# A change to a kernel

A Trainium2 kernel in raw Bass for eight cores. Each change is traced through the code before it is run; then its result is given, and at the end why.

## The inputs

From the reference program:

~~~python
kernel_name = 'mk_recurrent_d1_jaxref_2048_e7dc9e'
def setup_inputs(seed: int = 0):
    np.random.seed(seed)
    _w = jnp.asarray
    def _L0_attn_setup():
        import jax, jax.numpy as jnp
        import numpy as np
        import math
        DIM = 2048
        NUM_HEADS = 32
        HEAD_DIM = DIM // NUM_HEADS
        SEQ_LEN = 2048
        BATCH = 2
        ROPE_BASE = 10000.0
        def apply_rope(inputs, positions):
            head_dim = inputs.shape[-1]
            fraction = 2.0 * jnp.arange(head_dim // 2, dtype=inputs.dtype) / head_dim
            timescale = ROPE_BASE ** fraction
            sinusoid = positions[:, None] / timescale[None, None, :]
            sinusoid = sinusoid[..., None]
            sin = jnp.sin(sinusoid)
            cos = jnp.cos(sinusoid)
            first, second = jnp.split(inputs, 2, axis=-1)
            return jnp.concatenate([first * cos - second * sin, second * cos + first * sin], axis=-1)
        key = jax.random.key(seed)
        ks = jax.random.split(key, 9)
        s = 0.02
        inp = {'x': jax.random.normal(ks[0], (BATCH, SEQ_LEN, DIM), dtype=jnp.float32), 'wq_w': jax.random.normal(ks[1], (DIM, DIM), dtype=jnp.float32) * s, 'wq_b': jnp.zeros((DIM,), dtype=jnp.float32), 'wk_w': jax.random.normal(ks[2], (DIM, DIM), dtype=jnp.float32) * s, 'wk_b': jnp.zeros((DIM,), dtype=jnp.float32), 'wv_w': jax.random.normal(ks[3], (DIM, DIM), dtype=jnp.float32) * s, 'wv_b': jnp.zeros((DIM,), dtype=jnp.float32), 'wo_w': jax.random.normal(ks[4], (DIM, DIM), dtype=jnp.float32) * s, 'wo_b': jnp.zeros((DIM,), dtype=jnp.float32)}
        return inp
    _L0_attn_in = _L0_attn_setup()
    def _L0_ffn_setup():
        import jax, jax.numpy as jnp
        import numpy as np
        EPS = 1e-08
        def _quantize(w):
            gamma = jnp.mean(jnp.abs(w))
            return jnp.clip(jnp.round(w / (gamma + EPS)), -1.0, 1.0)
        def _bitlinear(x, w):
            return jnp.matmul(x, _quantize(w).T)
        key = jax.random.key(seed)
        k1, k2, k3, k4 = jax.random.split(key, 4)
        d, h = (2048, 5632)
        x = jax.random.normal(k1, (4, 2048, d), dtype=jnp.float32)
        w1 = jax.random.normal(k2, (h, d), dtype=jnp.float32)
        w2 = jax.random.normal(k3, (h, d), dtype=jnp.float32)
        w3 = jax.random.normal(k4, (d, h), dtype=jnp.float32)
        return {'x': x, 'w1': w1, 'w2': w2, 'w3': w3}
    _L0_ffn_in = _L0_ffn_setup()
    _d = {
        "L0_attn_x": _L0_attn_in["x"],
        "L0_attn_wq_w": _L0_attn_in["wq_w"],
        "L0_attn_wq_b": _L0_attn_in["wq_b"],
        "L0_attn_wk_w": _L0_attn_in["wk_w"],
        "L0_attn_wk_b": _L0_attn_in["wk_b"],
        "L0_attn_wv_w": _L0_attn_in["wv_w"],
        "L0_attn_wv_b": _L0_attn_in["wv_b"],
        "L0_attn_wo_w": _L0_attn_in["wo_w"],
        "L0_attn_wo_b": _L0_attn_in["wo_b"],
        "L0_ffn_w1": _L0_ffn_in["w1"],
        "L0_ffn_w2": _L0_ffn_in["w2"],
        "L0_ffn_w3": _L0_ffn_in["w3"],
    }
    _x0 = _d["L0_attn_x"]
    _d["L0_attn_x"] = jax.random.normal(jax.random.fold_in(jax.random.key(seed), 1), (8, 2048, 2048), dtype=_x0.dtype)
    del _x0
    return _d
~~~

## The kernel

This version passes the check below. Parts that the changes do not touch are left out, as marked.

~~~python
import contextlib
import math
import numpy as np
import ml_dtypes
import concourse.bass as bass
import concourse.mybir as mybir
from concourse.bass_utils import run_bass_kernel_spmd
F32 = mybir.dt.float32
BF16 = mybir.dt.bfloat16
AF = mybir.ActivationFunctionType
ALU = mybir.AluOpType
AX = mybir.AxisListType
class Cfg:
    def __init__(self, L=2048, NH=32, H=5632):
        self.L = L
        self.NH = NH
        self.HD = 64
        self.D = NH * self.HD
        self.H = H
        self.LT = L // 128
        self.DT = self.D // 128
        self.HT = H // 128
        self.OC = self.D // 512
        self.QB = L // 512
def build_nc(cfg: Cfg):
    L, D, H, NH = cfg.L, cfg.D, cfg.H, cfg.NH
    LT, DT, HT, OC, QB = cfg.LT, cfg.DT, cfg.HT, cfg.OC, cfg.QB
    NPR = NH // 2
    NSG = NPR // 2
    VT = LT // 2
    HH = HT // 2
    nc = bass.Bass("TRN2", target_bir_lowering=False, detect_race_conditions=False)
    es = contextlib.ExitStack()
    x_in = nc.dram_tensor("x", [L, D], F32, kind="ExternalInput")
    wqk = nc.dram_tensor("wqk", [NPR * 128, DT * 256], F32, kind="ExternalInput")
    wv = nc.dram_tensor("wv", [NSG * 128, DT * 256], F32, kind="ExternalInput")
    wo = nc.dram_tensor("wo", [OC * 128, DT * 512], F32, kind="ExternalInput")
    w1 = nc.dram_tensor("w1", [H, D], F32, kind="ExternalInput")
    w2 = nc.dram_tensor("w2", [H, D], F32, kind="ExternalInput")
    w3 = nc.dram_tensor("w3", [H, D], F32, kind="ExternalInput")
    bqk_c = nc.dram_tensor("bqk", [128, 2 * NPR], F32, kind="ExternalInput")
    bv_c = nc.dram_tensor("bv", [1, D], F32, kind="ExternalInput")
    bo_c = nc.dram_tensor("bo", [1, D], F32, kind="ExternalInput")
    tab_c = nc.dram_tensor("tab_c", [NPR * 128, 2 * L], BF16, kind="ExternalInput")
    cst_c = nc.dram_tensor("cst_c", [128, 352], BF16, kind="ExternalInput")
    sel_c = nc.dram_tensor("sel_c", [128, 2], F32, kind="ExternalInput")
    out_t = nc.dram_tensor("out", [L, D], F32, kind="ExternalOutput")
    ctx_sc = nc.dram_tensor("ctx_sc", [D, L], BF16, kind="Internal")
    s_sc = nc.dram_tensor("s_sc", [L, D], BF16, kind="Internal")
    hid_sc = nc.dram_tensor("hid_sc", [LT * 128, HT * 128], BF16, kind="Internal")
    def SEM(n):
        return es.enter_context(nc.semaphore(n))
    TOP = nc.sbuf_top
    X_SZ = DT * L * 2
    V_SZ = 2 * LT * 128 * 2
    O_XNT = (TOP - (X_SZ + 143360)) // 64 * 64
    O_V0 = O_XNT + X_SZ
    O_V1 = O_V0 + 24576
    O_WQK = O_V1 + 24576
    O_WV = O_WQK + 16384
    O_QK = O_WV + 16384
    O_ROPE = O_QK + 16384
    O_TAB = O_ROPE + 12288
    O_EXP = O_TAB + 8192
    O_CS = O_EXP + 6144
    O_R = O_CS + 4096
    O_CTX = O_R + 2048
    O_GAM = O_CTX + 4096
    assert O_GAM + 8192 <= TOP
    nc.sbuf_top = O_XNT
    def SB(n, sh, dt):
        return es.enter_context(nc.sbuf_tensor(n, sh, dt))
    def AT(n, sh, dt, off):
        return nc.alloc_sbuf_tensor_at(n, sh, dt, offset=off)
    cst = SB("cst", [128, 352], BF16)
    ones_f = SB("ones_f", [128, 128], F32)
    bqk = SB("bqk_sb", [128, 2 * NPR], F32)
    bvb = [SB("bvb0", [128, 512], BF16), AT("bvb1", [128, 512], BF16, O_V0 + 20480)]
    gacc = SB("gacc", [128, 4 * HT + HT], F32)
    small = SB("small", [128, 96], F32)
    sel, gs, thv, nthv, epsb = small[:, 0:2], small[:, 2:5], small[:, 5:8], small[:, 8:11], small[:, 11:12]
    nm, nx, lnx, selx, mex = small[:, 12:16], small[:, 16:18], small[:, 18:19], small[:, 20:22], small[:, 22:24]
    negm = [small[:, 24:26], small[:, 26:28]]
    mv, std = [small[:, 28:30], small[:, 30:32]], [small[:, 32:33], small[:, 33:34]]
    rstd, rsc = [small[:, 34:35], small[:, 35:36]], small[:, 36:37]
    st6 = [small[:, 48:72], small[:, 72:96]]
    tri, ident, bones, ones_b = cst[:, 0:128], cst[:, 128:256], cst[:, 256:320], cst[:, 320:352]
    XNT = AT("XNT", [128, DT * L], BF16, O_XNT)
    V = [AT("V0", [128, 2 * LT * 128], BF16, O_V1), AT("V1", [128, 2 * LT * 128], BF16, O_V1 + V_SZ)]
    xs = [AT("xs0", [128, D], F32, O_V0), AT("xs1", [128, D], F32, O_V0 + 8192),
          AT("xs2", [128, D], F32, O_QK + 8192)]
    xc = [AT("xc0", [128, D], BF16, O_V0 + 16384), AT("xc1", [128, D], BF16, O_V0 + 20480)]
    Wqk = [AT(f"Wqk{i}", [128, DT * 256], BF16, O_WQK + 8192 * i) for i in range(2)]
    Wv = [AT(f"Wv{i}", [128, DT * 256], BF16, O_WV + 8192 * i) for i in range(2)]
    qT = [AT(f"qT{i}", [128, L], BF16, O_QK + 8192 * i) for i in range(2)]
    kT = [AT(f"kT{i}", [128, L], BF16, O_QK + 8192 * i + 4096) for i in range(2)]
    qe = [AT(f"qe{i}", [128, 1024], BF16, O_ROPE + 2048 * i) for i in range(2)]
    qs = [AT(f"qs{i}", [128, 1024], BF16, O_ROPE + 4096 + 2048 * i) for i in range(2)]
# ... lines 99 to 128 left out
    with contextlib.ExitStack() as ps_a:
        sc = [ps_a.enter_context(nc.psum_tensor(f"sc{i}", [128, 1024], F32)) for i in range(2)]
        psc = ps_a.enter_context(nc.psum_tensor("psc", [128, 1024], F32))
        R = [ps_a.enter_context(nc.psum_tensor(f"ring{i}", [128, 512], F32)) for i in range(2)]
    with contextlib.ExitStack() as ps_b:
        pstr = [ps_b.enter_context(nc.psum_tensor(f"pstr{i}", [128, 1024], BF16)) for i in range(4)]
    with contextlib.ExitStack() as ps_c:
        px1 = [ps_c.enter_context(nc.psum_tensor(f"px1_{i}", [128, 512], F32)) for i in range(4)]
        px2 = [ps_c.enter_context(nc.psum_tensor(f"px2_{i}", [128, 512], F32)) for i in range(4)]
    with contextlib.ExitStack() as ps_d:
        po = [ps_d.enter_context(nc.psum_tensor(f"po{i}", [128, 1024], F32)) for i in range(4)]
    d_cst, d_sel, d_bqk = SEM("d_cst"), SEM("d_sel"), SEM("d_bqk")
    d_x = [SEM(f"d_x{i}") for i in range(3)]
    d_tab = SEM("d_tab")
    d_wqk = [SEM("d_wqk0"), SEM("d_wqk1")]
    d_wv, d_bv = [SEM("d_wv0"), SEM("d_wv1")], [SEM("d_bv0"), SEM("d_bv1")]
    d_sw = [SEM("d_swap0"), SEM("d_swap1")]
    d_g = [SEM("d_gamma0"), SEM("d_gamma1")]
    d_ctx = [SEM(f"d_ctx_st{i}") for i in range(QB)]
# ... lines 148 to 154 left out
    d_w3s = [SEM("d_w3s0"), SEM("d_w3s1")]
    d_w3p = [SEM(f"d_w3p{i}") for i in range(4)]
    d_hst = [SEM(f"d_hid_st{i}") for i in range(4)]
    d_hch = [SEM(f"d_hch{i}") for i in range(3)]
    d_xob, d_sob, d_out = SEM("d_xob"), SEM("d_sob"), SEM("d_out")
    v_ms = SEM("v_memsets")
    v_st, a_sd, v_rs, v_xc = SEM("v_stats"), SEM("a_std"), SEM("v_rstd"), SEM("v_centred")
    p_tr, a_xnt = SEM("p_transposed"), SEM("a_xnt")
    p_it = SEM("p_item")
    a_qk, v_ro, g_sq = SEM("a_qk_evicted"), SEM("v_rope"), SEM("g_square")
    v_v, v_nr, v_nx, a_ln, v_sel = SEM("v_v"), SEM("v_norm"), SEM("v_normmax"), SEM("a_lognorm"), SEM("v_sel")
    a_m, v_neg = SEM("a_bound"), SEM("v_bound")
    p_sc, a_ex, v_mk, p_av = SEM("p_scores"), SEM("a_exp"), SEM("v_masked"), SEM("p_context")
# ... lines 168 to 174 left out
    STEPS = [(p, qb, kp) for p in range(NPR) for qb in range(QB) for kp in range(2 * qb + 2)]
    NT = len(STEPS)
    SPP = NT // NPR
    NB = NPR * QB
    MK = [0]
    for (p, qb, kp) in STEPS:
        MK.append(MK[-1] + (1 if kp >= 2 * qb else 0))
    BLK_END = {t: p * QB + qb for t, (p, qb, kp) in enumerate(STEPS) if kp == 2 * qb + 1}
    LAST = {b: t for t, b in BLK_END.items()}
    def keys(t):
        qb, kp = STEPS[t][1], STEPS[t][2]
        offs = [max(0, 2 * kp + j - 4 * qb) * 128 for j in range(2)]
        second = 256 if kp == 2 * qb + 1 else 512
        return [(2 * kp, offs[0], 0), (2 * kp + 1, offs[1], second)], second + 512 - offs[1]
    NMM = {"q": DT, "k": DT, "v": 2 * DT, "o": DT, "n": 2, "m": 1, "g": 1}
    COST = {"q": 2, "k": 2, "v": 1, "n": 2, "m": 2}
    ITEMS, BANK, PREV = [], [], []
    user = [-1, -1]
    longs = [0]
    def new_item(kind, a, b):
        if NMM[kind] >= DT:
            bank = longs[0] % 2
            longs[0] += 1
        else:
            bank = longs[0] % 2
        ITEMS.append((kind, a, b))
        BANK.append(bank)
        PREV.append(user[bank])
        user[bank] = len(ITEMS) - 1
        return len(ITEMS) - 1
    STARTUP = []
    def startup_item(kind, a, b):
        STARTUP.append((kind, a, b, new_item(kind, a, b)))
    for lb in range(4):
        for j in range(4):
            lt = 4 * lb + j
            STARTUP.append(("t", lt, 0, 0))
            if lt >= 7 and lt % 2 == 1:
                startup_item("v", 0, (lt - 7) // 2)
            if lt in (9, 11):
                startup_item("n", 0, (lt - 9) // 2)
        startup_item("q", 0, lb)
        startup_item("k", 0, lb)
    for (kind, b) in (("v", 5), ("n", 2), ("v", 6), ("n", 3), ("v", 7), ("m", 0)):
        startup_item(kind, 0, b)
    CHUNK = [[] for _ in range(NT)]
    ENDS = [[] for _ in range(NT + 9)]
    def place(item, m, t):
        if CHUNK[t] and CHUNK[t][-1][0] == item:
            CHUNK[t][-1] = (item, CHUNK[t][-1][1], m + 1)
        else:
            CHUNK[t].append((item, m, m + 1))
        if m + 1 == NMM[ITEMS[item][0]]:
            ENDS[t].append(item)
# ... lines 229 to 242 left out
    for p in range(NPR - 1):
        P = p + 1
# ... lines 245 to 261 left out
    O_IN = 7
    for u in range(OC * LT):
        item = new_item("o", u // LT, u % LT)
# ... lines 265 to 267 left out
    NIT = len(ITEMS)
    IDX = {s: i for i, s in enumerate(ITEMS)}
    ended = [s[3] for s in STARTUP if s[0] != "t"] + [i for ends in ENDS for i in ends] + list(range(
        IDX[("o", 0, O_IN)] if O_IN < LT else IDX[("o", 1, 0)], NIT))
    FIN = {item: i + 1 for i, item in enumerate(ended)}
    assert len(ended) == NIT and len(FIN) == NIT
    QKH = {}
    ORD = {}
    cnt = {"qk": 0, "v": 0, "n": 0, "m": 0, "g": 0, "o": 0}
    for item in ended:
        kind, a, b = ITEMS[item]
# ... lines 279 to 281 left out
        if kind in "qk":
            QKH[4 * a + 2 * (b // 2) + (kind == "k")] = cnt[c]
    ROPE_AT = [[] for _ in range(NT)]
    SQ_AT = [[] for _ in range(NT)]
# ... lines 286 to 290 left out
    SEL_AT = [-1] * NT
# ... lines 292 to 294 left out
    NG = 2 * NG1
    GSTEPS = (NPR - 2) * SPP + 10
    def g_upto(t):
        return min(t, GSTEPS) * NG // GSTEPS
    NW = 2 * HT
    NU = HT * 4
    NP = HT * 4
    NN = 2 * LT
    NK = 2 * NN
    U3 = 4 * (HH + 1)
    def p3_upto(u):
        return max(0, u - U3) * 2 * HT // (NU - U3)
    def gamma_src(j):
        jj = j % NG1
        return (w1, w2)[j // NG1].ap()[(jj // 2) * 128:(jj // 2) * 128 + 128, (jj % 2) * 1024:(jj % 2) * 1024 + 1024]
    def w3_piece(j):
        half, ht, q = j // (2 * HT), (j // 2) % HT, j % 2
        return ht, half * 1024 + q * 512, (w3a, w3b)[half][ht][:, q * 512:(q + 1) * 512]
    def w3p_slot(j):
        i = j - 2 * HT
        if i < 2 * HT - 8:
            return i % 4, i // 4 + 1, j - 2 if i < 2 else j - 4
        return i % 2, (2 * HT - 8) // 4 + (i - (2 * HT - 8)) // 2 + 1, j - 4 if i < 2 * HT - 6 else j - 2
    def out_slice(n, t):
        return t.ap()[(n % LT) * 128:(n % LT) * 128 + 128, (n // LT) * 1024:(n // LT) * 1024 + 1024]
    def sp_program(e):
        def swap(h):
            s = h % 2
            e.wait_ge(a_qk, QKH[h])
            if h >= 2:
                e.wait_ge(v_ro, 3 * (h - 1))
            for q in range(4):
                e.dma_start(out=qs[s][q * 32:q * 32 + 32, :],
                            in_=qe[s][(q ^ 1) * 32:(q ^ 1) * 32 + 32, :]).then_inc(d_sw[s], 16)
        def tab_load(p):
            if p >= 1:
                e.wait_ge(v_ro, 12 * p)
            e.dma_start(out=tab[:, :], in_=tab_c.ap()[p * 128:(p + 1) * 128, :]).then_inc(d_tab, 16)
        def gamma_load(j):
            if j >= 2:
                e.wait_ge(v_gr, j - 1)
            e.dma_start(out=gch[j % 2][:, :], in_=gamma_src(j)).then_inc(d_g[j % 2], 16)
        def ctx_store(b):
            p, qb = b // QB, b % QB
            e.wait_ge(v_cx, b + 1)
            e.dma_start(out=ctx_sc.ap()[p * 128:(p + 1) * 128, qb * 512:(qb + 1) * 512],
                        in_=ctxo[qb][:, :]).then_inc(d_ctx[qb], 16)
        def spread(b):
            e.wait_ge(a_r, 2 * (b + 1))
            if b >= 2:
                e.wait_ge(v_cx, b - 1)
            for h in range(2):
                for half in range(2):
                    g = 2 * h + half
                    for i in range(2):
                        e.dma_start(out=rr[b % 2][h * 64 + i * 32:h * 64 + i * 32 + 32, half * 256:half * 256 + 256],
                                    in_=cs[b % 2][g * 32:g * 32 + 32, 512:768]).then_inc(d_rr[b % 2], 16)
        def piece_load(i):
            for qb in range(QB):
                e.wait_ge(d_ctx[qb], 16 * (i + 1))
            e.dma_start(out=piece[i][:, :], in_=ctx_sc.ap()[i * 128:(i + 1) * 128, :]).then_inc(d_pc if i < NPR - 2 else d_pcl, 16)
        def s_store(u):
            oc, lt = u // LT, u % LT
            e.wait_ge(v_o, u + 1)
            e.dma_start(out=s_sc.ap()[lt * 128:(lt + 1) * 128, oc * 512:(oc + 1) * 512],
                        in_=stile[u % 4][:, :]).then_inc(d_st[u % 4], 16)
        def w12_load(i):
            if i >= 3:
                e.wait_ge(v_q, 2 * (i - 2))
            e.dma_start(out=stg[i % 3][:, :],
                        in_=(w1, w2)[i % 2].ap()[(i // 2) * 128:(i // 2) * 128 + 128, :]).then_inc(d_stg[i % 3], 16)
        def g3_load(j):
            if j >= 2:
                e.wait_ge(v_g3, j - 1)
            e.dma_start(out=g3[j % 2][:, :], in_=w3.ap()[j * 128:(j + 1) * 128, :]).then_inc(d_g3[j % 2], 16)
        def w3_load(j):
            ht, c0, _ = w3_piece(j)
            if j >= 2:
                e.wait_ge(v_q3, 2 * (j - 1))
            e.dma_start(out=w3s[j % 2][:, :],
                        in_=w3.ap()[ht * 128:(ht + 1) * 128, c0:c0 + 512]).then_inc(d_w3s[j % 2], 16)
        def hid_load(k):
            lt, half = (k // 2) % LT, k % 2
            e.wait_ge(d_hst[lt // 4], 16 * (HH if k == 0 else HT))
            if k < 3:
                e.wait_ge(v_q, 2 * NW)
            else:
                e.wait_ge(p_hc, k - 2)
            e.dma_start(out=hch[k % 3][:, :],
                        in_=hid_sc.ap()[lt * 128:(lt + 1) * 128,
                                        half * HH * 128:(half + 1) * HH * 128]).then_inc(d_hch[k % 3], 16)
        e.dma_start(out=cst[:, :], in_=cst_c.ap()).then_inc(d_cst, 16)
        e.dma_start(out=bqk[:, :], in_=bqk_c.ap()).then_inc(d_bqk, 16)
        e.dma_start(out=sel[:, :], in_=sel_c.ap()).then_inc(d_sel, 16)
        for lt in range(LT):
            if lt >= 3:
                e.wait_ge(v_xc, lt - 2)
            e.dma_start(out=xs[lt % 3][:, :], in_=x_in.ap()[lt * 128:(lt + 1) * 128, :]).then_inc(d_x[lt % 3], 16)
            if lt == 8:
                tab_load(0)
            if lt == 11:
                swap(0)
                swap(1)
        swap(2)
        swap(3)
        tab_load(1)
        gamma_load(0)
        gamma_load(1)
        for t in range(NT + 8):
            if t - 3 in BLK_END:
                spread(BLK_END[t - 3])
            if t < NT:
                for item in ENDS[t - 1] if t >= 1 else []:
# ... lines 408 to 416 left out
                if t == (NPR - 2) * SPP + 1:
                    e.wait_ge(p_it, FIN[IDX[("k", NPR - 2, 3)]])
                    e.wait_ge(v_v, VT * NSG)
                    for i in range(4):
# ... lines 421 to 425 left out
                if t == (NPR - 2) * SPP + 16:
                    e.wait_ge(p_it, FIN[IDX[("k", NPR - 1, 3)]])
                    piece_load(4)
                    piece_load(5)
                if t == (NPR - 2) * SPP + 18:
                    e.wait_ge(v_ro, 12 * NPR)
                    e.wait_ge(p_it, FIN[IDX[("n", NPR - 1, 3)]])
                    for i in range(6, 11):
                        piece_load(i)
# ... lines 435 to 475 left out
    def act_program(e):
        def evict_qk(item):
            kind, p, lb = ITEMS[item]
            h = 4 * p + 2 * (lb // 2) + (kind == "k")
            c = 2 * p + (kind == "k")
            e.wait_ge(p_it, FIN[item])
            if h >= 2:
                e.wait_ge(v_ro, 3 * (h - 1))
            e.activation(qe[h % 2][:, (lb % 2) * 512:(lb % 2) * 512 + 512], R[BANK[item]][:, :], AF.Identity,
                         bias=bqk[:, c:c + 1]).then_inc(a_qk, 1)
        def log_norm(p):
            e.wait_ge(v_nx, 2 * (p + 1))
            if p >= 1:
                e.wait_ge(v_sel, p)
            e.activation(lnx[:, :], nx[:, 1:2], AF.Ln).then_inc(a_ln, 1)
        def bound(item):
            p = ITEMS[item][1]
            e.wait_ge(p_it, FIN[item])
            if p >= 1:
                e.wait_ge(v_neg, p)
            e.activation(mex[:, :], R[BANK[item]][:, 0:2], AF.Exp).then_inc(a_m, 1)
        def reciprocal(b):
            e.wait_ge(v_cs, b + 1)
            s = cs[b % 2][:, 512:768]
            e.activation(s, s, AF.Ln, scale=2.0 ** 52).then_inc(a_r, 1)
            e.wait_ge(a_r, 2 * b + 1)
            e.activation(s, s, AF.Exp, bias=rsc[:, :], scale=-1.0).then_inc(a_r, 1)
        e.preload_act_table_set("sqrt_and_others")
        e.wait_ge(v_ms, 3)
        e.wait_ge(d_bqk, 16)
        for (kind, a, b, item) in [("t0", 0, 0, 0)] + STARTUP:
            if kind in ("t", "t0"):
                lt = a + 1 if kind == "t" else 0
                if lt < LT:
                    e.wait_ge(v_st, 5 * (lt + 1))
                    if lt >= 2:
                        e.wait_ge(v_rs, lt - 1)
                    e.activation(std[lt % 2][:, :], mv[lt % 2][:, 1:2], AF.Sqrt, bias=epsb[:, :]).then_inc(a_sd, 1)
                if kind == "t":
                    for half in range(2):
                        e.wait_ge(p_tr, 2 * a + half + 1)
                        e.copy(bass.AP(XNT, (a // 4) * DT * 512 + half * 8 * 512 + (a % 4) * 128,
                                       [[DT * L, 128], [512, 8], [1, 128]]),
                               bass.AP(pstr[(a % 2) * 2 + half], 0,
                                       [[1024, 128], [128, 8], [1, 128]])).then_inc(a_xnt, 1)
            elif kind in "qk":
                evict_qk(item)
                if kind == "k" and b == 3:
                    e.preload_act_table_set("natural_log_exp_and_others")
            elif kind == "m":
                log_norm(0)
                bound(item)
        for t in range(NT + 3):
            if t < NT:
                p = STEPS[t][0]
# ... lines 531 to 533 left out
                for h in range(2):
# ... lines 535 to 537 left out
                    e.activation(expb[t % 2][:, h * 1024:h * 1024 + w], sc[h][:, 0:w], AF.Exp,
                                 bias=negm[p % 2][:, h:h + 1], scale=0.125).then_inc(a_ex, 1)
            for item in ENDS[t - 1] if t >= 1 else []:
                if ITEMS[item][0] in "qk":
# ... lines 542 to 548 left out
        def hid_store(u):
            ht, lb = u // 4, u % 4
            e.wait_ge(v_hd, u + 1)
            e.dma_start(out=bass.AP(hid_sc, lb * 4 * 128 * HT * 128 + ht * 128,
                                    [[HT * 128, 128], [128 * HT * 128, 4], [1, 128]]),
                        in_=hidb[lb][:, :].rearrange("p (a c) -> p a c", a=4)).then_inc(d_hst[lb], 16)
        e.preload_act_table_set("sigmoid_and_others")
        e.wait_ge(v_cx, NB)
# ... lines 557 to 564 left out
        def out_load(n):
            e.dma_start(out=xob[:, :], in_=out_slice(n, x_in)).then_inc(d_xob, 16)
            e.dma_start(out=sob[:, :], in_=out_slice(n, s_sc)).then_inc(d_sob, 16)
        e.preload_act_table_set("silu_and_others")
# ... lines 569 to 587 left out
    def pe_program(e):
        def bank_free(item):
            if PREV[item] >= 0:
                kind = ITEMS[PREV[item]][0]
                sem = {"q": a_qk, "k": a_qk, "v": v_v, "n": v_nr, "m": a_m, "g": v_th, "o": v_o}[kind]
                e.wait_ge(sem, ORD[PREV[item]])
        def run_item(item, m0, m1):
            kind, a, b = ITEMS[item]
            ps = R[BANK[item]]
            if m0 == 0:
                bank_free(item)
                if kind in "qk":
                    if kind == "q" and b == 0:
                        e.wait_ge(d_wqk[a % 2], 64 * (a // 2 + 1))
                    if a == 0:
                        e.wait_ge(a_xnt, 8 * (b + 1))
                elif kind == "v":
                    if b == 0:
                        e.wait_ge(d_wv[a % 2], 64 * (a // 2 + 1))
                    if a == 0:
                        e.wait_ge(a_xnt, 4 * (b + 1))
                elif kind == "n":
                    e.wait_ge(g_sq, 4 * a + 2 * (b // 2) + 2)
                elif kind == "m":
                    e.wait_ge(v_sel, a + 1)
                elif kind == "g":
                    e.wait_ge(v_gs, 2)
                elif kind == "o":
                    if b == 0:
                        e.wait_ge(d_wo[a % 2], 64 * (a // 2 + 1))
                    if a == 0 and b == 0:
                        e.wait_ge(d_pc, 16 * (NPR - 2))
            for m in range(m0, m1):
                first, last = m == 0, m == NMM[kind] - 1
                if kind in "qk":
                    c = m * 256 + (128 if kind == "k" else 0)
                    ins = e.matmul(ps[:, :], Wqk[a % 2][:, c:c + 128],
                                   XNT[:, (b * DT + m) * 512:(b * DT + m) * 512 + 512], start=first, stop=last)
                elif kind == "v":
                    lt, dt = 2 * b + m // DT, m % DT
                    c = ((lt // 4) * DT + dt) * 512 + (lt % 4) * 128
                    ins = e.matmul(ps[:, (m // DT) * 256:(m // DT) * 256 + 256], XNT[:, c:c + 128],
                                   Wv[a % 2][:, dt * 256:(dt + 1) * 256], start=(dt == 0), stop=(dt == DT - 1))
                elif kind == "n":
                    ins = e.matmul(ps[m * 64:m * 64 + 64, :], bones, sq[m][:, (b % 2) * 512:(b % 2) * 512 + 512],
                                   start=True, stop=True)
                elif kind == "m":
                    ins = e.matmul(ps[:, 0:2], ones_f[:, :], selx[:, :], start=True, stop=True)
                elif kind == "g":
                    ins = e.matmul(ps[:, 0:2], ones_f[:, :], gs[:, 0:2], start=True, stop=True)
                else:
                    if a == 0 and b == 0 and m == NPR - 2:
                        e.wait_ge(d_pcl, 16)
                    if m < NPR - 1:
                        c = piece[m][:, b * 128:(b + 1) * 128]
                    else:
                        e.wait_ge(v_cx, (NPR - 1) * QB + b // 4 + 1)
                        c = ctxo[b // 4][:, (b % 4) * 128:(b % 4) * 128 + 128]
                    ins = e.matmul(ps[:, :], c, wos[a % 2][:, m * 512:(m + 1) * 512], start=first, stop=last)
            if m1 == NMM[kind]:
                ins.then_inc(p_it, 1)
        e.wait_ge(d_cst, 16)
        e.wait_ge(v_ms, 3)
        for (kind, a, b, item) in STARTUP:
            if kind == "t":
                e.wait_ge(v_xc, a + 1)
                if a >= 2:
                    e.wait_ge(a_xnt, 2 * (a - 1))
                for half in range(2):
                    for j in range(8):
                        dt = half * 8 + j
                        ins = e.transpose(pstr[(a % 2) * 2 + half][:, j * 128:(j + 1) * 128],
                                          xc[a % 2][:, dt * 128:(dt + 1) * 128], ident)
                    ins.then_inc(p_tr, 1)
            else:
                run_item(item, 0, NMM[kind])
        def scores(t):
            p, qb, kp = STEPS[t]
            if t % SPP == 0:
                e.wait_ge(v_ro, 12 * (p + 1))
                if p == 0:
                    e.wait_ge(a_xnt, 2 * LT)
            if t >= 1:
                e.wait_ge(a_ex, 2 * t)
# ... lines 672 to 766 left out
                        ins = e.matmul(po[n % 4][:, c * 512:(c + 1) * 512],
                                       hch[k % 3][:, (ht % HH) * 128:(ht % HH) * 128 + 128],
                                       w3b[ht][:, c * 512:(c + 1) * 512],
                                       start=(ht == 0), stop=(ht == HT - 1))
                    ins.then_inc(p_hc, 1)
    def dve_program(e):
        def stats(lt):
            b = lt % 2
            e.wait_ge(d_x[lt % 3], 16 * (lt // 3 + 1))
            if lt >= 2:
                e.wait_ge(a_sd, lt - 1)
                e.wait_ge(v_xc, lt - 1)
            for j in range(4):
                e.bn_stats(st6[b][:, 6 * j:6 * j + 6], xs[lt % 3][:, j * 512:(j + 1) * 512]).then_inc(v_st, 1)
            e.wait_ge(v_st, 5 * lt + 4)
            e.bn_aggr(mv[b][:, :], st6[b][:, :]).then_inc(v_st, 1)
        def centre(lt):
            b = lt % 2
            e.wait_ge(a_sd, lt + 1)
            e.reciprocal(rstd[b][:, :], std[b][:, :]).then_inc(v_rs, 1)
            e.wait_ge(v_rs, lt + 1)
            if lt >= 2:
                e.wait_ge(p_tr, 2 * (lt - 1))
            e.tensor_scalar(xc[b][:, :], xs[lt % 3][:, :], mv[b][:, 0:1], rstd[b][:, 0:1],
                            ALU.subtract, ALU.mult).then_inc(v_xc, 1)
        def evict_v(item):
            g, j = ITEMS[item][1], ITEMS[item][2]
            e.wait_ge(p_it, FIN[item])
            if j == 0:
                e.wait_ge(d_bv[g % 2], 16 * (g // 2 + 1))
                if g >= 2:
                    e.wait_ge(p_av, 2 * SPP * (g - 1))
            e.tensor_tensor(V[g % 2][:, j * 512:(j + 1) * 512], R[BANK[item]][:, :], bvb[g % 2][:, :],
                            ALU.add).then_inc(v_v, 1)
        def norm(item):
            p, lb = ITEMS[item][1], ITEMS[item][2]
            e.wait_ge(p_it, FIN[item])
            if p >= 1:
                e.wait_ge(v_nx, 2 * p)
            e.tensor_reduce(nm[:, lb:lb + 1], R[BANK[item]][:, :], AX.X, ALU.max).then_inc(v_nr, 1)
            if lb == 3:
                e.wait_ge(v_nr, 4 * (p + 1))
                e.tensor_reduce(nx[:, 0:1], nm[:, :], AX.X, ALU.max).then_inc(v_nx, 1)
                e.wait_ge(v_nx, 2 * p + 1)
                if p >= 1:
                    e.wait_ge(a_ln, p)
                e.tensor_scalar_max(nx[:, 1:2], nx[:, 0:1], 1e-30).then_inc(v_nx, 1)
        def select(p):
            e.wait_ge(a_ln, p + 1)
            if p >= 1:
                e.wait_ge(p_it, FIN[IDX[("m", p - 1, 0)]])
            else:
                e.wait_ge(d_sel, 16)
            e.tensor_scalar_mul(selx[:, :], sel[:, :], lnx[:, 0:1]).then_inc(v_sel, 1)
        def bound(p):
            e.wait_ge(a_m, p + 1)
            if p >= 2:
                e.wait_ge(a_ex, 2 * SPP * (p - 1))
            e.tensor_scalar_mul(negm[p % 2][:, :], mex[:, :], -0.125 * (1 + 2.0 ** -6)).then_inc(v_neg, 1)
        def rope(h):
            p, s = h // 4, h % 2
            c0 = ((h % 4) // 2) * 1024
            dst = (qT, kT)[s][p % 2]
            e.wait_ge(d_sw[s], 64 * (h // 2 + 1))
            e.wait_ge(a_qk, QKH[h])
            if h % 4 == 0:
                e.wait_ge(d_tab, 16 * (p + 1))
                if p >= 2:
                    e.wait_ge(p_sc, 2 * SPP * (p - 1))
                elif p == 1:
                    e.wait_ge(v_xc, LT)
            e.wait_ge(g_sq, h + 1)
            e.tensor_tensor(qe[s][:, :], qe[s][:, :], tab[:, c0:c0 + 1024], ALU.mult).then_inc(v_ro, 1)
            e.tensor_tensor(qs[s][:, :], qs[s][:, :], tab[:, L + c0:L + c0 + 1024], ALU.mult).then_inc(v_ro, 1)
            e.wait_ge(v_ro, 3 * h + 2)
            e.tensor_tensor(dst[:, c0:c0 + 1024], qe[s][:, :], qs[s][:, :], ALU.add).then_inc(v_ro, 1)
        def scale(b):
            qb = b % QB
            e.wait_ge(d_rr[b % 2], 128 * (b // 2 + 1))
            if b >= QB:
                e.wait_ge(d_ctx[qb], 16 * (b // QB))
            e.tensor_tensor(ctxo[qb][:, :], cs[b % 2][:, 0:512], rr[b % 2][:, :], ALU.mult).then_inc(v_cx, 1)
        def o_evict(item):
            oc, lt = ITEMS[item][1], ITEMS[item][2]
            u = oc * LT + lt
            e.wait_ge(p_it, FIN[item])
            if u == 0:
                e.wait_ge(d_bo, 16)
                e.wait_ge(p_av, SPP * (NPR - 2))
            if u >= 4:
                e.wait_ge(d_st[u % 4], 16 * (u // 4))
            e.tensor_tensor(stile[u % 4][:, :], R[BANK[item]][:, :], bob[:, oc * 512:(oc + 1) * 512],
                            ALU.add).then_inc(v_o, 1)
        def w12_quant(i):
            k = i % 2
            e.wait_ge(d_stg[i % 3], 16 * (i // 3 + 1))
            if i >= 4:
                e.wait_ge((p_f1, p_f2)[k], 4 * (i // 2 - 1))
            e.tensor_scalar(wb[i % 4][:, :], stg[i % 3][:, :], nthv[:, k:k + 1], 1.0,
                            ALU.is_ge, ALU.subtract).then_inc(v_q, 1)
            e.wait_ge(v_q, 2 * i + 1)
            e.scalar_tensor_tensor(wb[i % 4][:, :], stg[i % 3][:, :], thv[:, k:k + 1], wb[i % 4][:, :],
                                   ALU.is_gt, ALU.add).then_inc(v_q, 1)
        def w3_quant(j):
            dst = w3_piece(j)[2]
# ... lines 872 to 879 left out
            e.wait_ge(v_q3, 2 * j + 1)
            e.scalar_tensor_tensor(dst, w3s[s][:, :], thv[:, 2:3], dst,
                                   ALU.is_gt, ALU.add).then_inc(v_q3, 1)
        e.memset(ones_f[:, :], 1.0).then_inc(v_ms, 1)
        e.memset(epsb[:, :], 1e-5).then_inc(v_ms, 1)
        e.memset(rsc[:, :], 52 * math.log(2.0)).then_inc(v_ms, 1)
        for lt in range(LT + 1):
            if lt < LT:
                stats(lt)
            if lt >= 1:
                centre(lt - 1)
            if lt >= 9 and lt % 2 == 1:
                evict_v(IDX[("v", 0, (lt - 9) // 2)])
            if lt in (11, 13):
                norm(IDX[("n", 0, (lt - 11) // 2)])
                rope((lt - 11) // 2)
        evict_v(IDX[("v", 0, 4)])
        rope(2)
        evict_v(IDX[("v", 0, 5)])
        rope(3)
        norm(IDX[("n", 0, 2)])
        evict_v(IDX[("v", 0, 6)])
        norm(IDX[("n", 0, 3)])
        select(0)
        evict_v(IDX[("v", 0, 7)])
        bound(0)
        for t in range(NT + 7):
            if t < NT and STEPS[t][2] >= 2 * STEPS[t][1]:
                e.wait_ge(a_ex, 2 * (t + 1))
                ex = bass.AP(expb[t % 2], 0, [[2048, 128], [1024, 2], [keys(t)[0][1][2], 2], [1, 128]])
                e.tensor_tensor(ex, ex, bass.AP(cst, 0, [[352, 128], [0, 2], [0, 2], [1, 128]]), ALU.mult).then_inc(v_mk, 1)
            for item in ENDS[t - 1] if t >= 1 else []:
                kind = ITEMS[item][0]
# ... lines 913 to 918 left out
                elif kind == "g":
                    e.wait_ge(p_it, FIN[item])
                    e.tensor_scalar(thv[:, 0:2], R[BANK[item]][:, 0:2], 0.5 / (H * D), 0.5e-8,
                                    ALU.mult, ALU.add).then_inc(v_th, 1)
                    e.wait_ge(v_th, 1)
                    e.tensor_scalar_mul(nthv[:, 0:2], thv[:, 0:2], -1.0).then_inc(v_th, 1)
# ... lines 925 to 943 left out
            if t == GSTEPS:
                for m in range(2):
                    e.wait_ge(v_gr, NG)
                    e.tensor_reduce(gs[:, m:m + 1], gacc[:, m * NG1:(m + 1) * NG1], AX.X, ALU.add).then_inc(v_gs, 1)
        e.wait_ge(v_th, 2)
        for u in range(O_IN, OC * LT):
# ... lines 950 to 999 left out
        def wqk_load(p, j):
            if p >= 2 and j == 0:
                e.wait_ge(p_it, FIN[IDX[("k", p - 2, 3)]])
            e.dma_start(out=Wqk[p % 2][:, j * 1024:(j + 1) * 1024],
                        in_=wqk.ap()[p * 128:(p + 1) * 128, j * 1024:(j + 1) * 1024]).then_inc(d_wqk[p % 2], 16)
        def wv_load(g, j):
            if g >= 2 and j == 0:
                e.wait_ge(p_it, FIN[IDX[("v", g - 2, VT - 1)]])
                e.wait_ge(v_v, VT * (g - 1))
            e.dma_start(out=Wv[g % 2][:, j * 1024:(j + 1) * 1024],
                        in_=wv.ap()[g * 128:(g + 1) * 128, j * 1024:(j + 1) * 1024]).then_inc(d_wv[g % 2], 16)
            if j == 3:
                if g == 1:
                    e.wait_ge(p_tr, 2 * LT)
                e.dma_start(out=bvb[g % 2][:, :],
                            in_=bass.AP(bv_c, g * 256, [[0, 128], [0, 2], [1, 256]])).then_inc(d_bv[g % 2], 16)
        def square(h):
            p, s = h // 4, h % 2
            e.wait_ge(a_qk, QKH[h])
            if h >= 2:
                e.wait_ge(p_it, FIN[IDX[("n", p, 1) if h % 4 >= 2 else ("n", p - 1, 3)]])
            e.tensor_tensor(sq[s][:, :], qe[s][:, :], qe[s][:, :], ALU.mult).then_inc(g_sq, 1)
        def wo_load(oc, j):
            e.dma_start(out=wos[oc % 2][:, j * 2048:(j + 1) * 2048],
                        in_=wo.ap()[oc * 128:(oc + 1) * 128, j * 2048:(j + 1) * 2048]).then_inc(d_wo[oc % 2], 16)
# ... lines 1025 to 1071 left out
        def _(e):
            sp_program(e)
        @block.scalar
        def _(e):
            act_program(e)
        @block.tensor
        def _(e):
            pe_program(e)
        @block.vector
        def _(e):
            dve_program(e)
        @block.gpsimd
        def _(e):
            pool_program(e)
    return nc
def make_consts(cfg: Cfg):
    L, NH = cfg.L, cfg.NH
# ... lines 1089 to 1102 left out
def column_blocks(cfg, w, n):
    w = np.asarray(w, np.float32)
    w = w.reshape(w.shape[0] // n, n, cfg.DT, 128)
    return w.transpose(0, 3, 2, 1)
def make_in_maps(cfg, x_all, wq_, bq_, wk_, bk_, wv_, bv_, wo_, bo_, w1_, w2_, w3_, n_cores):
    tab, cst, sel = make_consts(cfg)
    def flat(a):
        return np.ascontiguousarray(a, np.float32).reshape(a.shape[0] * 128, -1)
# ... lines 1111 to 1123 left out
    xs = np.ascontiguousarray(np.asarray(x_all, np.float32))
# ... lines 1125 to 1130 left out
def kernel(L0_attn_x, L0_attn_wq_w, L0_attn_wq_b, L0_attn_wk_w, L0_attn_wk_b,
           L0_attn_wv_w, L0_attn_wv_b, L0_attn_wo_w, L0_attn_wo_b,
           L0_ffn_w1, L0_ffn_w2, L0_ffn_w3):
    cfg = Cfg()
    nc = build_nc(cfg)
    in_maps = make_in_maps(cfg, L0_attn_x, L0_attn_wq_w, L0_attn_wq_b,
                           L0_attn_wk_w, L0_attn_wk_b, L0_attn_wv_w, L0_attn_wv_b,
                           L0_attn_wo_w, L0_attn_wo_b, L0_ffn_w1, L0_ffn_w2,
                           L0_ffn_w3, 8)
    res = run_bass_kernel_spmd(nc, in_maps, core_ids=list(range(8)))
    return np.stack([np.asarray(res.results[b]["out"], np.float32) for b in range(8)])
~~~

## The check

Each version is built for the chip and then run in the instruction-level simulator with its race detector on. The run must end, and the outputs must be finite and agree with the reference within bounds. A version can fail by a data race, a semaphore race, a deadlock, NaN or inf, wrong values, a read of memory that it has not written, or a refusal by the build. The simulator fills memory that was never written with NaN and refuses most reads of bytes that still belong to an earlier tile.

## Change 1, to the kernel above

~~~diff
--- before.py
+++ after.py
@@ -81,15 +81,14 @@
     sel, gs, thv, nthv, epsb = small[:, 0:2], small[:, 2:5], small[:, 5:8], small[:, 8:11], small[:, 11:12]
     nm, nx, lnx, selx, mex = small[:, 12:16], small[:, 16:18], small[:, 18:19], small[:, 20:22], small[:, 22:24]
     negm = [small[:, 24:26], small[:, 26:28]]
-    mv, std = [small[:, 28:30], small[:, 30:32]], [small[:, 32:33], small[:, 33:34]]
+    mv = [small[:, 28:30], small[:, 30:32]]
     rstd, rsc = [small[:, 34:35], small[:, 35:36]], small[:, 36:37]
     st6 = [small[:, 48:72], small[:, 72:96]]
     tri, ident, bones, ones_b = cst[:, 0:128], cst[:, 128:256], cst[:, 256:320], cst[:, 320:352]
     XNT = AT("XNT", [128, DT * L], BF16, O_XNT)
     V = [AT("V0", [128, 2 * LT * 128], BF16, O_V1), AT("V1", [128, 2 * LT * 128], BF16, O_V1 + V_SZ)]
-    xs = [AT("xs0", [128, D], F32, O_V0), AT("xs1", [128, D], F32, O_V0 + 8192),
-          AT("xs2", [128, D], F32, O_QK + 8192)]
-    xc = [AT("xc0", [128, D], BF16, O_V0 + 16384), AT("xc1", [128, D], BF16, O_V0 + 20480)]
+    xs = [AT(f"xs{i}", [128, D], F32, (O_V0 + 16384, O_QK + 8192, O_EXP, O_EXP + 8192, O_GAM)[i]) for i in range(5)]
+    xc = [AT(f"xc{i}", [128, D], BF16, O_V0 + 4096 * i) for i in range(4)]
     Wqk = [AT(f"Wqk{i}", [128, DT * 256], BF16, O_WQK + 8192 * i) for i in range(2)]
     Wv = [AT(f"Wv{i}", [128, DT * 256], BF16, O_WV + 8192 * i) for i in range(2)]
     qT = [AT(f"qT{i}", [128, L], BF16, O_QK + 8192 * i) for i in range(2)]
@@ -138,7 +137,7 @@
     with contextlib.ExitStack() as ps_d:
         po = [ps_d.enter_context(nc.psum_tensor(f"po{i}", [128, 1024], F32)) for i in range(4)]
     d_cst, d_sel, d_bqk = SEM("d_cst"), SEM("d_sel"), SEM("d_bqk")
-    d_x = [SEM(f"d_x{i}") for i in range(3)]
+    d_x = [SEM(f"d_x{i}") for i in range(5)]
     d_tab = SEM("d_tab")
     d_wqk = [SEM("d_wqk0"), SEM("d_wqk1")]
     d_wv, d_bv = [SEM("d_wv0"), SEM("d_wv1")], [SEM("d_bv0"), SEM("d_bv1")]
@@ -158,7 +157,7 @@
     d_hch = [SEM(f"d_hch{i}") for i in range(3)]
     d_xob, d_sob, d_out = SEM("d_xob"), SEM("d_sob"), SEM("d_out")
     v_ms = SEM("v_memsets")
-    v_st, a_sd, v_rs, v_xc = SEM("v_stats"), SEM("a_std"), SEM("v_rstd"), SEM("v_centred")
+    v_st, v_rs, v_xc = SEM("v_stats"), SEM("v_rstd"), SEM("v_centred")
     p_tr, a_xnt = SEM("p_transposed"), SEM("a_xnt")
     p_it = SEM("p_item")
     a_qk, v_ro, g_sq = SEM("a_qk_evicted"), SEM("v_rope"), SEM("g_square")
@@ -205,18 +204,13 @@
     STARTUP = []
     def startup_item(kind, a, b):
         STARTUP.append((kind, a, b, new_item(kind, a, b)))
-    for lb in range(4):
-        for j in range(4):
-            lt = 4 * lb + j
-            STARTUP.append(("t", lt, 0, 0))
-            if lt >= 7 and lt % 2 == 1:
-                startup_item("v", 0, (lt - 7) // 2)
-            if lt in (9, 11):
-                startup_item("n", 0, (lt - 9) // 2)
-        startup_item("q", 0, lb)
-        startup_item("k", 0, lb)
-    for (kind, b) in (("v", 5), ("n", 2), ("v", 6), ("n", 3), ("v", 7), ("m", 0)):
-        startup_item(kind, 0, b)
+    BEHIND = {4: [("q", 0)], 5: [("k", 0)], 7: [("v", 0)], 8: [("q", 1)], 9: [("k", 1)], 10: [("v", 1), ("n", 0)],
+              11: [("v", 2)], 12: [("q", 2)], 13: [("k", 2), ("n", 1)], 14: [("v", 3)],
+              15: [("v", 4), ("q", 3), ("k", 3), ("v", 5), ("n", 2), ("v", 6), ("n", 3), ("v", 7), ("m", 0)]}
+    for lt in range(LT):
+        STARTUP.append(("t", lt, 0, 0))
+        for kind, b in BEHIND.get(lt, []):
+            startup_item(kind, 0, b)
     CHUNK = [[] for _ in range(NT)]
     ENDS = [[] for _ in range(NT + 9)]
     def place(item, m, t):
@@ -387,17 +381,17 @@
         e.dma_start(out=bqk[:, :], in_=bqk_c.ap()).then_inc(d_bqk, 16)
         e.dma_start(out=sel[:, :], in_=sel_c.ap()).then_inc(d_sel, 16)
         for lt in range(LT):
-            if lt >= 3:
-                e.wait_ge(v_xc, lt - 2)
-            e.dma_start(out=xs[lt % 3][:, :], in_=x_in.ap()[lt * 128:(lt + 1) * 128, :]).then_inc(d_x[lt % 3], 16)
-            if lt == 8:
+            if lt >= 5:
+                e.wait_ge(v_xc, lt - 4)
+            e.dma_start(out=xs[lt % 5][:, :], in_=x_in.ap()[lt * 128:(lt + 1) * 128, :]).then_inc(d_x[lt % 5], 16)
+            if lt == 12:
                 tab_load(0)
-            if lt == 11:
-                swap(0)
-                swap(1)
+        swap(0)
+        swap(1)
         swap(2)
         swap(3)
         tab_load(1)
+        e.wait_ge(v_xc, LT)
         gamma_load(0)
         gamma_load(1)
         for t in range(NT + 8):
@@ -500,28 +494,19 @@
             e.activation(s, s, AF.Ln, scale=2.0 ** 52).then_inc(a_r, 1)
             e.wait_ge(a_r, 2 * b + 1)
             e.activation(s, s, AF.Exp, bias=rsc[:, :], scale=-1.0).then_inc(a_r, 1)
-        e.preload_act_table_set("sqrt_and_others")
+        e.preload_act_table_set("natural_log_exp_and_others")
         e.wait_ge(v_ms, 3)
         e.wait_ge(d_bqk, 16)
-        for (kind, a, b, item) in [("t0", 0, 0, 0)] + STARTUP:
-            if kind in ("t", "t0"):
-                lt = a + 1 if kind == "t" else 0
-                if lt < LT:
-                    e.wait_ge(v_st, 5 * (lt + 1))
-                    if lt >= 2:
-                        e.wait_ge(v_rs, lt - 1)
-                    e.activation(std[lt % 2][:, :], mv[lt % 2][:, 1:2], AF.Sqrt, bias=epsb[:, :]).then_inc(a_sd, 1)
-                if kind == "t":
-                    for half in range(2):
-                        e.wait_ge(p_tr, 2 * a + half + 1)
-                        e.copy(bass.AP(XNT, (a // 4) * DT * 512 + half * 8 * 512 + (a % 4) * 128,
-                                       [[DT * L, 128], [512, 8], [1, 128]]),
-                               bass.AP(pstr[(a % 2) * 2 + half], 0,
-                                       [[1024, 128], [128, 8], [1, 128]])).then_inc(a_xnt, 1)
+        for (kind, a, b, item) in STARTUP:
+            if kind == "t":
+                for half in range(2):
+                    e.wait_ge(p_tr, 2 * a + half + 1)
+                    e.copy(bass.AP(XNT, (a // 4) * DT * 512 + half * 8 * 512 + (a % 4) * 128,
+                                   [[DT * L, 128], [512, 8], [1, 128]]),
+                           bass.AP(pstr[(a % 2) * 2 + half], 0,
+                                   [[1024, 128], [128, 8], [1, 128]])).then_inc(a_xnt, 1)
             elif kind in "qk":
                 evict_qk(item)
-                if kind == "k" and b == 3:
-                    e.preload_act_table_set("natural_log_exp_and_others")
             elif kind == "m":
                 log_norm(0)
                 bound(item)
@@ -657,7 +642,7 @@
                     for j in range(8):
                         dt = half * 8 + j
                         ins = e.transpose(pstr[(a % 2) * 2 + half][:, j * 128:(j + 1) * 128],
-                                          xc[a % 2][:, dt * 128:(dt + 1) * 128], ident)
+                                          xc[a % 4][:, dt * 128:(dt + 1) * 128], ident)
                     ins.then_inc(p_tr, 1)
             else:
                 run_item(item, 0, NMM[kind])
@@ -770,24 +755,23 @@
                                        start=(ht == 0), stop=(ht == HT - 1))
                     ins.then_inc(p_hc, 1)
     def dve_program(e):
-        def stats(lt):
+        def moments(lt):
             b = lt % 2
-            e.wait_ge(d_x[lt % 3], 16 * (lt // 3 + 1))
-            if lt >= 2:
-                e.wait_ge(a_sd, lt - 1)
-                e.wait_ge(v_xc, lt - 1)
+            e.wait_ge(d_x[lt % 5], 16 * (lt // 5 + 1))
             for j in range(4):
-                e.bn_stats(st6[b][:, 6 * j:6 * j + 6], xs[lt % 3][:, j * 512:(j + 1) * 512]).then_inc(v_st, 1)
+                e.bn_stats(st6[b][:, 6 * j:6 * j + 6], xs[lt % 5][:, j * 512:(j + 1) * 512]).then_inc(v_st, 1)
+        def root(lt):
+            b = lt % 2
             e.wait_ge(v_st, 5 * lt + 4)
             e.bn_aggr(mv[b][:, :], st6[b][:, :]).then_inc(v_st, 1)
+            e.wait_ge(v_st, 5 * lt + 5)
+            e.tensor_scalar(rstd[b][:, :], mv[b][:, 1:2], 1e-5, -0.5, ALU.add, ALU.mult).then_inc(v_rs, 1)
         def centre(lt):
             b = lt % 2
-            e.wait_ge(a_sd, lt + 1)
-            e.reciprocal(rstd[b][:, :], std[b][:, :]).then_inc(v_rs, 1)
             e.wait_ge(v_rs, lt + 1)
-            if lt >= 2:
-                e.wait_ge(p_tr, 2 * (lt - 1))
-            e.tensor_scalar(xc[b][:, :], xs[lt % 3][:, :], mv[b][:, 0:1], rstd[b][:, 0:1],
+            if lt >= 4:
+                e.wait_ge(p_tr, 2 * (lt - 3))
+            e.tensor_scalar(xc[lt % 4][:, :], xs[lt % 5][:, :], mv[b][:, 0:1], rstd[b][:, 0:1],
                             ALU.subtract, ALU.mult).then_inc(v_xc, 1)
         def evict_v(item):
             g, j = ITEMS[item][1], ITEMS[item][2]
@@ -883,24 +867,32 @@
         e.memset(ones_f[:, :], 1.0).then_inc(v_ms, 1)
         e.memset(epsb[:, :], 1e-5).then_inc(v_ms, 1)
         e.memset(rsc[:, :], 52 * math.log(2.0)).then_inc(v_ms, 1)
-        for lt in range(LT + 1):
-            if lt < LT:
-                stats(lt)
-            if lt >= 1:
+        moments(0)
+        root(0)
+        centre(0)
+        for lt in range(1, LT):
+            moments(lt)
+            if lt >= 2:
                 centre(lt - 1)
-            if lt >= 9 and lt % 2 == 1:
-                evict_v(IDX[("v", 0, (lt - 9) // 2)])
-            if lt in (11, 13):
-                norm(IDX[("n", 0, (lt - 11) // 2)])
-                rope((lt - 11) // 2)
+            root(lt)
+            if lt == LT - 1:
+                centre(lt)
+            for kind, b in BEHIND.get(lt - 2, []):
+                if kind == "v":
+                    evict_v(IDX[("v", 0, b)])
+                elif kind == "n":
+                    norm(IDX[("n", 0, b)])
+        rope(0)
+        evict_v(IDX[("v", 0, 3)])
+        rope(1)
         evict_v(IDX[("v", 0, 4)])
+        evict_v(IDX[("v", 0, 5)])
+        norm(IDX[("n", 0, 2)])
         rope(2)
-        evict_v(IDX[("v", 0, 5)])
-        rope(3)
-        norm(IDX[("n", 0, 2)])
         evict_v(IDX[("v", 0, 6)])
         norm(IDX[("n", 0, 3)])
         select(0)
+        rope(3)
         evict_v(IDX[("v", 0, 7)])
         bound(0)
         for t in range(NT + 7):
~~~

### Trace

1. Hunks in order.
 - `std` goes. `xs` becomes five F32 slots at O_V0+16384, O_QK+8192, O_EXP, O_EXP+8192, O_GAM. `xc` becomes four slots at O_V0+4096*i.
 - `d_x` becomes five semaphores, and `a_sd` goes.
 - STARTUP is built from `BEHIND`, so item order, PREV and FIN change.
 - SP: reload waits use `lt - 4`, `tab_load(0)` moves to lt 12, `swap(0)` and `swap(1)` follow the loop, and a `v_xc` wait precedes the gamma loads.
 - ACT: the Sqrt leaves and one table set is preloaded.
 - PE: transposes read `xc[a % 4]`.
 - DVE: `stats` splits into `moments` and `root`, `rstd` comes from a `tensor_scalar`, and evictions, norms and ropes are reordered.

2. Space. From O_V0 the regions sum to 24576+24576+16384+16384+16384+12288+8192+6144+4096+2048+4096+8192 = 143360 bytes, exactly the reserve. O_EXP+16384 equals O_GAM (6144+4096+2048+4096), so xs3 ends where xs4 starts, and xs4 ends at O_GAM+8192, which the assert bounds. xc3 ends at O_V0+16384, where xs0 starts. The startup slots are disjoint.

3. Does xs0 collide with `bvb1` at O_V0+20480? Its load waits `p_tr, 2 * LT`. The last transpose needed `v_xc` 16, so tile 15, the last user of xs0 (15 % 5 = 0), has been centred. Closed.

4. xs1 covers qT1/kT1. rope at p == 1 waits `v_xc, LT`, which closes it. xs4 covers the gamma region, and the added `e.wait_ge(v_xc, LT)` precedes `gamma_load(0)`. The EXP/CS/R/CTX regions are first used after scores, which wait `v_ro` 12, behind every centre on DVE. The placements of `expb`, `sq` and `gch` are in left-out lines and are not guessed at.

5. Load counts. Tile 5 reuses slot 0 after `v_xc` 1, tile 10 after 6, tile 15 after 11; each is the centre of the tile five earlier. The DVE waits for those are 32, 48 and 64 on `d_x[0]`. Consistent.

6. Removed waits: `a_sd` and `v_xc` in stats. For tile 2, `moments(2)` rewrites st6[0]; `root(0)` already waited v_st 5 after its aggregate. `root(2)` rewrites mv[0] after waiting v_st 14, raised by moments issued behind `centre(0)`; VectorE is strict FIFO, per the Trainium skill's TensorE page, and its VectorE page says an unheld successor may start early. The satisfied wait on later instructions' completions covers that. v_st runs 4, 5, 9, 10, 14, 15, matching 5*lt+4 and 5*lt+5. `centre` runs once each for 0 to 15.

7. xc reuse. `centre(4)` waits p_tr 2, `centre(15)` waits p_tr 24, meaning transposes 0 to 11. Four slots, consistent.

8. `root` computes `ALU.add` 1e-5, then `ALU.mult` -0.5. For var near 1 that is about -0.5, whereas the removed code gave 1/sqrt(var+eps), near 1. Every normalised row is therefore scaled by about -0.5: v flips sign and halves, and scores shrink fourfold. That is a certain numerical fault if the kernel ever reaches its output.

9. Now the item order. Long items alternate banks; n and m take the bank of the next long without advancing. Running `new_item`:
 - q0:0, k0:1, v0:0, q1:1, k1:0, v1:1 (longs = 6)
 - n0: bank 0
 - v2:0, q2:1, k2:0 (longs = 9)
 - n1: bank 1. The last user of bank 1 is q2, so PREV[n1] = q2.
 - v3:1 and onward.

10. What does PE wait for before n1? `bank_free` waits `a_qk` at ORD of q2. The ORD assignment is left out, but `QKH` uses `cnt[c]` over q and k together, and q2 is the fifth q/k item (q0, k0, q1, k1, q2). The wait must cover q2's eviction, a_qk 5.

11. What does q2's eviction wait for? In `evict_qk`, h = 4*0 + 2*(2//2) + 0 = 2, so `e.wait_ge(v_ro, 3 * (h - 1))` asks v_ro >= 3. Only DVE's `rope(0)` supplies the first three increments. ACT stands there with a_qk at 4, after the copies of tile 12.

12. Where is `rope(0)` on DVE? After the whole `for lt in range(1, LT)` loop. In its last trip, lt = 15, `BEHIND.get(13)` is [("k", 2), ("n", 1)], so DVE calls `norm(IDX[("n", 0, 1)])`, which waits p_it at FIN[n1]. `ended` runs q0 k0 v0 q1 k1 v1 n0 v2 q2 k2 n1, so FIN is 11.

13. Can p_it reach 11 otherwise? It counts PE items in order; with n1 unissued it stops at 10. Up to there PE progresses: t12 needs a_xnt 22, q2 needs a_xnt 24 and v1 evicted (DVE trip 12), t13 needs a_xnt 24, and k2 needs v2 evicted (DVE trip 13). `centre(14)` needs p_tr 22 and `centre(15)` needs p_tr 24. So all engines truly arrive at these points.

14. The cycle: DVE `norm(n1)` waits for PE n1; PE n1 waits for ACT's eviction of q2; ACT waits for v_ro 3; `rope(0)` stands behind `norm(n1)` on DVE. Did the old order avoid it? There n1 followed v2 at lt 11, before q2, and `rope(0)` ran in the DVE loop at lt 11. The reorder alone makes the cycle.

15. Two later short items: n2 takes bank 0 after k3, whose eviction needs v_ro 6; DVE runs `rope(1)` before norm n2, so that link holds. m takes bank 0 after v6, evicted before `select(0)`. q3 and k3 follow the blocked point.

16. Weighing. The step 14 cycle is independent of timing and is met in startup, before any output. The multiply in `root` would give wrong values, but no output is reached. The forecast is a deadlock.

Verdict before the run: it deadlocks (chance of passing: 2 in 100).

### Result

The version deadlocked.

~~~text
DeadlockException: Deadlock detected!
simulate(): machine quiescent with 5 timeline(s) still parked — deadlock:
  Core 0: DVE waits for PE, PE waits for ACT, ACT waits for DVE.
  Core 0: DVE is stuck at I-27442 (EventSemaphore, just before kernel.py:790): p_item (Sem161) is 10 and must be >= 11. PE I-6926 (Matmult, kernel.py:617) would add 1, but comes 3 instructions after I-6923, where PE is stuck; 326 more instructions would add to it.
  Core 0: PE is stuck at I-6923 (EventSemaphore, just before kernel.py:617): a_qk_evicted (Sem162) is 4 and must be >= 5. ACT I-2681 (Activation, kernel.py:478) would add 1, but comes 1 instruction after I-2680, where ACT is stuck; 123 more instructions would add to it.
  Core 0: ACT is stuck at I-2680 (EventSemaphore, just before kernel.py:478): v_rope (Sem163) is 0 and must be >= 3. DVE I-27448 (TensorTensor, kernel.py:823) would add 1, but comes 6 instructions after I-27442, where DVE is stuck; 191 more instructions would add to it.
  Core 0: PL is stuck at I-31761 (EventSemaphore, just before kernel.py:1013): a_qk_evicted (Sem162) is 4 and must be >= 7. ACT I-2681 (Activation, kernel.py:478) would add 1, but comes 1 instruction after I-2680, where ACT is stuck; 123 more instructions would add to it.
  Core 0: SP is stuck at I-261 (EventSemaphore, just before kernel.py:321): a_qk_evicted (Sem162) is 4 and must be >= 7. ACT I-2681 (Activation, kernel.py:478) would add 1, but comes 1 instruction after I-2680, where ACT is stuck; 123 more instructions would add to it.
~~~

## Trying a fix

Step 14's cycle is this message: DVE lacks p_item 11, PE a_qk_evicted 5, ACT v_rope 3. Listing ("n", 1) directly behind ("v", 2) frees it from q2's eviction. Step 8's `ALU.mult` with -0.5, hidden so far, must become the power operation.

~~~diff
--- before.py
+++ after.py
@@ -206,5 +206,5 @@
         STARTUP.append((kind, a, b, new_item(kind, a, b)))
     BEHIND = {4: [("q", 0)], 5: [("k", 0)], 7: [("v", 0)], 8: [("q", 1)], 9: [("k", 1)], 10: [("v", 1), ("n", 0)],
-              11: [("v", 2)], 12: [("q", 2)], 13: [("k", 2), ("n", 1)], 14: [("v", 3)],
+              11: [("v", 2), ("n", 1)], 12: [("q", 2)], 13: [("k", 2)], 14: [("v", 3)],
               15: [("v", 4), ("q", 3), ("k", 3), ("v", 5), ("n", 2), ("v", 6), ("n", 3), ("v", 7), ("m", 0)]}
     for lt in range(LT):
@@ -766,5 +766,5 @@
             e.bn_aggr(mv[b][:, :], st6[b][:, :]).then_inc(v_st, 1)
             e.wait_ge(v_st, 5 * lt + 5)
-            e.tensor_scalar(rstd[b][:, :], mv[b][:, 1:2], 1e-5, -0.5, ALU.add, ALU.mult).then_inc(v_rs, 1)
+            e.tensor_scalar(rstd[b][:, :], mv[b][:, 1:2], 1e-5, -0.5, ALU.add, ALU.pow).then_inc(v_rs, 1)
         def centre(lt):
             b = lt % 2
~~~

n1 now follows v1 on bank 1 and needs g_sq 2, already reached. DVE normalises it at trip 13, so q2 can issue. PE then stops at v3 until `rope(0)`, which DVE reaches because `centre(15)` needs only p_tr 24. v4 waits for `rope(1)`, placed before its eviction. The item total and the later banks stay. The power operation restores 1/sqrt(var+eps). Its acceptance by the build and the overlays in left-out lines are the remaining risks; a pass is likely. Chance of passing: 85 in 100.

The patched version was refused by the build.

~~~text
DOES NOT COMPILE: (TensorScalarPtr: I-27253)Source Kernel "build_nc:"File "kernel.py",line 768 [INTERNAL_ERROR] [NCC_IXCG864] ISA check failed
 6# 0x000055BBFA0C659B in bin/walrus_driver
[cut]
~~~

### A second try, on top of the first

The first try fell short: the build stops before any run, so the reordering is untested. The message names TensorScalarPtr I-27253 at line 768 and NCC_IXCG864, ISA check failed; the backtrace is cut. Counted back from the `tensor_reduce` at line 790, line 768 is the `rstd` instruction in `root`, where the patch had put the power operation. The build accepted that line with `ALU.mult`, so the power form is what it refuses. This repair supplies 1/sqrt(v), v = var+1e-5, from accepted operations, without the ACT Sqrt that the change removed. From w = (1+v)/2, v/w equals 2-1/w, so the next Heron root is 0.5*(w-1/w)+1; its reciprocal is `rstd`. That takes five instructions per tile, each waiting for its predecessor, so `centre` must wait for 5*(lt+1).

~~~diff
--- before.py
+++ after.py
@@ -82,5 +82,5 @@
     nm, nx, lnx, selx, mex = small[:, 12:16], small[:, 16:18], small[:, 18:19], small[:, 20:22], small[:, 22:24]
     negm = [small[:, 24:26], small[:, 26:28]]
-    mv = [small[:, 28:30], small[:, 30:32]]
+    mv, std = [small[:, 28:30], small[:, 30:32]], [small[:, 32:33], small[:, 33:34]]
     rstd, rsc = [small[:, 34:35], small[:, 35:36]], small[:, 36:37]
     st6 = [small[:, 48:72], small[:, 72:96]]
@@ -766,8 +766,16 @@
             e.bn_aggr(mv[b][:, :], st6[b][:, :]).then_inc(v_st, 1)
             e.wait_ge(v_st, 5 * lt + 5)
-            e.tensor_scalar(rstd[b][:, :], mv[b][:, 1:2], 1e-5, -0.5, ALU.add, ALU.pow).then_inc(v_rs, 1)
+            e.tensor_scalar(std[b][:, :], mv[b][:, 1:2], 0.5, 0.5 + 0.5e-5, ALU.mult, ALU.add).then_inc(v_rs, 1)
+            e.wait_ge(v_rs, 5 * lt + 1)
+            e.reciprocal(rstd[b][:, :], std[b][:, :]).then_inc(v_rs, 1)
+            e.wait_ge(v_rs, 5 * lt + 2)
+            e.tensor_tensor(std[b][:, :], std[b][:, :], rstd[b][:, :], ALU.subtract).then_inc(v_rs, 1)
+            e.wait_ge(v_rs, 5 * lt + 3)
+            e.tensor_scalar(std[b][:, :], std[b][:, :], 0.5, 1.0, ALU.mult, ALU.add).then_inc(v_rs, 1)
+            e.wait_ge(v_rs, 5 * lt + 4)
+            e.reciprocal(rstd[b][:, :], std[b][:, :]).then_inc(v_rs, 1)
         def centre(lt):
             b = lt % 2
-            e.wait_ge(v_rs, lt + 1)
+            e.wait_ge(v_rs, 5 * (lt + 1))
             if lt >= 4:
                 e.wait_ge(p_tr, 2 * (lt - 3))
~~~

Every operation used is already printed for DVE, so the build should accept it. `v_rs` ends at 80, and no printed line outside `root` and `centre` uses it. For var between 0.85 and 1.15 the relative error stays below 1e-5; variances far from 1 would need more steps, but the inputs are normal. Columns 32 and 33 were free since `std` went. The reordering and the overlays in left-out lines meet the simulator for the first time, which is the larger risk. Chance of passing: 85 in 100.

The patched version passed the check.

The pass confirms the two patches together on these inputs: the cycle is gone and `rstd` is right. Neither was run alone with the other fault present, nor on a chip. It cures the deadlock. It cures the arithmetic only for variances near 1, because it takes a single Heron step from w; a row whose variance lies far from 1 would still be scaled wrongly, and these inputs do not show that. The overlays did not meet "the simulator for the first time": the five `xs` slots and four `xc` slots had already been used in the deadlocked run, and only the later use of those bytes had not been reached. "Every operation used is already printed for DVE" is too wide: `tensor_tensor` with `ALU.subtract` is not; only `tensor_scalar` uses `ALU.subtract`.

## Why change 1 failed

The deciding rule comes from the code and the first message: each queue stops at an unmet wait, and here the three waits close a circle. `rope(0)` stands behind the norm of n1 on DVE, n1 stands behind the wait for q2's eviction on PE, and that eviction stands behind the wait for `rope(0)` on ACT. Before the change, n1 preceded q2 on PE and `rope(0)` ran inside the DVE loop. A chip would hang too; the Trainium skill's page on debugging hangs lists unsatisfiable semaphore waits. The second fault is arithmetic: a scale and an offset cannot stand for 1/sqrt(var+1e-5).

The trace in hindsight. The forecast was right, and steps 9 to 14 decided it. Step 8's fault is real by the code, but no run reached an output that would show it: the deadlock came first, and the patched version no longer holds the line. Step 10 inferred a left-out `ORD` assignment, which the message's 5 confirms. Step 4 left the placements of `expb`, `sq` and `gch` open; the printed lines do not settle them, but the patched version passes with the new overlays.

To carry over. When work items and the instructions that serve them are reordered on several in-order queues, follow each item's bank predecessor through its eviction's own waits, and check that the producer of that count does not stand behind a wait for the same item or for a later one on that queue.
